# A change to a kernel

A Trainium2 kernel in Tile for eight cores. Each change is traced through the code before it is run; then its result is given, and at the end why.

## The reference

~~~python
import numpy as np
import jax
import jax.numpy as jnp
def _softmax(x, axis=-1):
    return jax.nn.softmax(x, axis=axis)
def _gelu(x):
    return jax.nn.gelu(x, approximate=True)
def _silu(x):
    return jax.nn.silu(x)
def _sigmoid(x):
    return jax.nn.sigmoid(x)
def _layernorm(x, axis=-1, eps=1e-05):
    m = jnp.mean(x, axis=axis, keepdims=True)
    v = jnp.var(x, axis=axis, keepdims=True)
    return (x - m) / jnp.sqrt(v + eps)
def _scatter_add(tgt, idx, src, axis=0):
    return tgt.at[idx].add(src)
def _segment_sum(src, seg, n):
    return jax.ops.segment_sum(src, seg, n)
kernel_name = 'mk_sandwich_d1_jaxref_r4_d23767'
def setup_float32(seed: int=0):
    np.random.seed(seed)
    _w = jnp.asarray
    def _L0_attn_setup():
        import jax, jax.numpy as jnp
        import numpy as np
        def log_g(x):
            return jnp.where(x >= 0, jnp.log(jax.nn.relu(x) + 0.5), -jax.nn.softplus(-x))
        key = jax.random.key(0)
        k1, k2, k3 = jax.random.split(key, 3)
        B, S, D = (4, 1024, 512)
        D_INNER = int(D * 1.5)
        x = jax.random.normal(k1, (B, S, D), dtype=jnp.float32)
        w_hg = jax.random.normal(k2, (D, 2 * D_INNER), dtype=jnp.float32) * D ** (-0.5)
        w_out = jax.random.normal(k3, (D_INNER, D), dtype=jnp.float32) * D_INNER ** (-0.5)
        return {'x': x, 'w_hg': w_hg, 'w_out': w_out}
    _L0_attn_in = _L0_attn_setup()
    def _L0_ffn_setup():
        import jax, jax.numpy as jnp
        import numpy as np
        NUM_EXPERTS = 8
        TOP_K = 2
        EMB = 512
        MLP = 1024
        B, S = (4, 256)
        key = jax.random.key(0)
        ks = jax.random.split(key, 5)
        scale_x = 1.0
        return {'x': jax.random.normal(ks[0], (B, S, EMB), dtype=jnp.float32), 'gate_kernel': jax.random.normal(ks[1], (EMB, NUM_EXPERTS), dtype=jnp.float32) / np.sqrt(EMB), 'w0_kernel': jax.random.normal(ks[2], (NUM_EXPERTS, EMB, MLP), dtype=jnp.float32) / np.sqrt(EMB), 'w1_kernel': jax.random.normal(ks[3], (NUM_EXPERTS, EMB, MLP), dtype=jnp.float32) / np.sqrt(EMB), 'wo_kernel': jax.random.normal(ks[4], (NUM_EXPERTS, MLP, EMB), dtype=jnp.float32) / np.sqrt(MLP)}
    _L0_ffn_in = _L0_ffn_setup()
    _d = {'L0_attn_x': _L0_attn_in['x'], 'L0_attn_w_hg': _L0_attn_in['w_hg'], 'L0_attn_w_out': _L0_attn_in['w_out'], 'L0_ffn_gate_kernel': _L0_ffn_in['gate_kernel'], 'L0_ffn_w0_kernel': _L0_ffn_in['w0_kernel'], 'L0_ffn_w1_kernel': _L0_ffn_in['w1_kernel'], 'L0_ffn_wo_kernel': _L0_ffn_in['wo_kernel']}
    _x0 = _d['L0_attn_x']
    _d['L0_attn_x'] = jax.random.normal(jax.random.fold_in(jax.random.key(0), 1), (2, 1024, 512), dtype=_x0.dtype)
    del _x0
    return _d
def reference_float32(L0_attn_x, L0_attn_w_hg, L0_attn_w_out, L0_ffn_gate_kernel, L0_ffn_w0_kernel, L0_ffn_w1_kernel, L0_ffn_wo_kernel):
    def _L0_attn_ref(x, w_hg, w_out):
        import jax, jax.numpy as jnp
        import numpy as np
        def log_g(x):
            return jnp.where(x >= 0, jnp.log(jax.nn.relu(x) + 0.5), -jax.nn.softplus(-x))
        hg = jnp.einsum('bsd,de->bse', x, w_hg)
        hidden, gate = jnp.split(hg, 2, axis=-1)
        log_coeffs = -jax.nn.softplus(gate)
        log_z = -jax.nn.softplus(-gate)
        log_values = log_z + log_g(hidden)
        a_star = jnp.cumsum(log_coeffs, axis=1)
        log_h = a_star + jax.lax.cumlogsumexp(log_values - a_star, axis=1)
        h = jnp.exp(log_h)
        out = jnp.einsum('bse,ed->bsd', h, w_out)
        return out
    def _L0_ffn_ref(x, gate_kernel, w0_kernel, w1_kernel, wo_kernel):
        import jax, jax.numpy as jnp
        import numpy as np
        NUM_EXPERTS = 8
        TOP_K = 2
        EMB = 512
        MLP = 1024
        B, S = (4, 256)
        gate_logits = jnp.einsum('bsd,de->bse', x, gate_kernel)
        top_k_weights, top_k_indices = jax.lax.top_k(gate_logits, TOP_K)
        top_k_weights = jax.nn.softmax(top_k_weights.astype(jnp.float32), axis=-1).astype(x.dtype)
        one_hot = jax.nn.one_hot(top_k_indices, NUM_EXPERTS, dtype=x.dtype)
        combine = jnp.einsum('bsk,bske->bse', top_k_weights, one_hot)
        h0 = jnp.einsum('bsd,edm->bsem', x, w0_kernel)
        h1 = jnp.einsum('bsd,edm->bsem', x, w1_kernel)
        inter = jax.nn.silu(h0) * h1
        out = jnp.einsum('bse,bsem,emd->bsd', combine, inter, wo_kernel)
        return out
    x = L0_attn_x
    x = x + _layernorm(_L0_attn_ref(_layernorm(x, axis=-1), L0_attn_w_hg, L0_attn_w_out), axis=-1)
    x = x + _layernorm(_L0_ffn_ref(_layernorm(x, axis=-1), L0_ffn_gate_kernel, L0_ffn_w0_kernel, L0_ffn_w1_kernel, L0_ffn_wo_kernel), axis=-1)
    return x
_drawn_inputs = setup_float32
def setup_float32(seed=0):
    import zlib
    import numpy as np
    out = dict(_drawn_inputs(seed))
    spreads = {}
    factors = {}
    for name, (base, spread) in spreads.items():
        noise = np.random.default_rng([zlib.crc32(name.encode()), seed]).standard_normal(out[name].shape)
        drawn = base * np.exp(spread * noise) if base else spread * noise
        out[name] = jnp.asarray(drawn.astype(out[name].dtype))
    for name, factor in factors.items():
        out[name] = (out[name] * factor).astype(out[name].dtype)
    return out
def setup_inputs():
    return {k: jnp.asarray(v).astype(jnp.bfloat16) for k, v in setup_float32(0).items()}
def reference(**inputs):
    out = reference_float32(**{k: v.astype(jnp.float32) for k, v in inputs.items()})
    return jax.tree.map(lambda v: v.astype(jnp.bfloat16), out)
~~~

## The kernel

This version passes the check below.

~~~python
import numpy as np
from concourse import dve_ops, mybir
import concourse.bass as bass
from concourse.libnrt import PhysicalAddress, get_dma_mask_from_physical, logical_to_physical_core_id
BF = mybir.dt.bfloat16
F16 = mybir.dt.float16
F32 = mybir.dt.float32
I32 = mybir.dt.int32
U32 = mybir.dt.uint32
ALU = mybir.AluOpType
ACT = mybir.ActivationFunctionType
ET = mybir.EngineType
RG = [list(range(8))]
EPS = 1e-5
DEPTH = 4
NE = 4
W = 512
BIG = 3.38e38
YW = 768
def input_shard_spec():
    return {
        "L0_attn_x": ("core_a", ("core_b", "hbm"), None),
        "L0_ffn_w0_kernel": ("hbm", None, None),
        "L0_ffn_w1_kernel": ("hbm", None, None),
        "L0_ffn_wo_kernel": ("hbm", None, None),
    }
def kernel(tc, ins, outs):
    nc = tc.nc
    pe = nc.tensor
    x_in = ins["L0_attn_x"]
    whg_in = ins["L0_attn_w_hg"]
    wout_in = ins["L0_attn_w_out"]
    g_in = ins["L0_ffn_gate_kernel"]
    w0_in, w1_in, wo_in = ins["L0_ffn_w0_kernel"], ins["L0_ffn_w1_kernel"], ins["L0_ffn_wo_kernel"]
    out = outs[0]
    ctab = np.zeros((8, 20), np.float32)
    for c in range(8):
        for s in range(8):
            m = 1.0 if (s // 4 == c // 4 and s % 4 < c % 4) else 0.0
            ctab[c, s] = m
            ctab[c, 8 + s] = 1.0 - m
        ctab[c, 16:20] = NE * (c % 2) + np.arange(NE)
    ctab_t = nc.inline_tensor(ctab, name="ctab")
    sb_cm = tc.sbuf_pool(name="sb", bufs=1)
    sb = sb_cm.__enter__()
    at_cm = tc.sbuf_pool(name="at", bufs=1)
    ps_cm = tc.psum_pool(name="ps", bufs=1)
    ps = ps_cm.__enter__()
    at = at_cm.__enter__()
    chain = []
    def load(dst, src):
        d = nc.sync.dma_start(out=dst, in_=src)
        if len(chain) >= DEPTH:
            tc.add_manual_dep(d.ins, chain[-DEPTH].ins.name, mybir.DependencyInfo(mybir.DependencyClass.Sync, mybir.DependencyReason.DATA), reason="pace")
        chain.append(d)
    x_sb = sb.tile([128, 2, 512], BF, name="x_sb")
    nc.sync.dma_start(out=x_sb[:, 0], in_=x_in[0, 0:128])
    nc.scalar.dma_start(out=x_sb[:, 1], in_=x_in[0, 128:256])
    whg = at.tile([128, 4, 1536], BF, name="whg")
    whg_v = whg_in.rearrange("(k p) e -> p k e", p=128)
    for lo in (0, 384):
        nc.sync.dma_start(out=whg[:, :, lo:lo + 384], in_=whg_v[:, :, lo:lo + 384])
        nc.sync.dma_start(out=whg[:, :, 768 + lo:1152 + lo], in_=whg_v[:, :, 768 + lo:1152 + lo])
    wout = at.tile([128, 6, 512], BF, name="wout")
    nc.sync.dma_start(out=wout[:], in_=wout_in.rearrange("(k p) d -> p k d", p=128))
    gk = sb.tile([128, 4, 8], BF, name="gk")
    nc.sync.dma_start(out=gk[:], in_=g_in.rearrange("(k p) e -> p k e", p=128))
    pid = nc.sync.partition_id()
    cm = sb.tile([128, 20], F32, name="cm")
    nc.sync.dma_start(out=cm[:], in_=ctab_t[bass.ds(pid, 1), :].to_broadcast([128, 20]))
    wts, walls = [], []
    for e in range(NE):
        wall = sb.tile([128, 24, 512], BF, name=f"wall_{e}")
        walls.append(wall)
        w0 = wall[:, 0:8].rearrange("p (k a) m -> p k (a m)", a=2)
        w1 = wall[:, 8:16].rearrange("p (k a) m -> p k (a m)", a=2)
        wo = wall[:, 16:24]
        for dst, srcw in ((w0, w0_in[e]), (w1, w1_in[e]), (wo, wo_in[e])):
            n = dst.shape[1]
            sv = srcw.rearrange("(k p) m -> p k m", p=128)
            for q in range(4):
                load(dst[:, q * n // 4:(q + 1) * n // 4], sv[:, q * n // 4:(q + 1) * n // 4])
        wts.append((w0, w1, wo))
    hb = [ps.tile([128, 512], F32, name=f"hb{i}") for i in range(4)]
    yb = [ps.tile([128, 512], F32, name=f"yb{i}") for i in range(2)]
    G = ps.tile([128, 512], F32, name="G")
    CP = ps.tile([128, 512], F32, name="CP")
    H0 = CP[:].bitcast(F16)[:, 0:512].rearrange("p (a b) -> p a b", a=4)
    H = [H0, yb[1][:].bitcast(F16)[:, 0:512].rearrange("p (a b) -> p a b", a=4)]
    zb = sb.tile([128, 512], BF, name="zb")
    nc.vector.memset(zb[:], 0.0)
    def warm(n, rhs):
        for _ in range(n):
            pe.matmul(hb[3][:, 0:rhs.shape[1]], zb[:, 0:128], rhs, start=True, stop=True, skip_group_check=True)
    for z in (G, CP):
        pe.matmul(z[:], zb[:, 0:128], zb[:], start=True, stop=True, skip_group_check=True)
    warm(7, zb[:])
    tiny = sb.tile([128, 1], F32, name="tiny")
    nc.vector.memset(tiny[:], 0.0)
    nc.scalar.activation(tiny[:], tiny[:], ACT.Sigmoid)
    nhalf = sb.tile([128, 1], F32, name="nhalf")
    nc.vector.memset(nhalf[:], -0.5)
    ebase = sb.tile([128, 4], F32, name="ebase")
    nc.vector.memset(ebase[:], float(np.e))
    mone = sb.tile([128, 4], F32, name="mone")
    nc.vector.memset(mone[:], -1.0)
    zeros = sb.tile([128, 256], F32, name="zeros")
    nc.vector.memset(zeros[:], 0.0)
    onesf = sb.tile([128, 9], F32, name="onesf")
    nc.vector.memset(onesf[:], 1.0)
    ones16 = sb.tile([128, 128], F16, name="ones16")
    nc.gpsimd.memset(ones16[:], 1.0)
    id16 = sb.tile([128, 128], F16, name="id16")
    nc.gpsimd.affine_select(out=id16[:], in_=ones16[:], pattern=[[-1, 128]], compare_op=ALU.is_equal, fill=0.0, base=0, channel_multiplier=1)
    ones = sb.tile([128, 128], BF, name="ones")
    nc.gpsimd.memset(ones[:], 1.0)
    tri = sb.tile([128, 128], BF, name="tri")
    nc.gpsimd.affine_select(out=tri[:], in_=ones[:], pattern=[[1, 128]], compare_op=ALU.is_gt, fill=0.0, base=0, channel_multiplier=-1)
    idb = sb.tile([128, 128], BF, name="idb")
    nc.gpsimd.affine_select(out=idb[:], in_=ones[:], pattern=[[-1, 128]], compare_op=ALU.is_equal, fill=0.0, base=0, channel_multiplier=1)
    def rstd(mv, nm):
        rs = sb.tile([128, 1], F32, name=f"rs_{nm}")
        ve = sb.tile([128, 1], F32, name=f"ve_{nm}")
        nc.vector.tensor_scalar(out=ve[:], in0=mv[:, 1:2], scalar1=EPS, scalar2=None, op0=ALU.add)
        nc.gpsimd.tensor_tensor(out=rs[:], in0=ve[:], in1=nhalf[:], op=ALU.pow)
        return rs
    def stats(srcap, nm):
        st = sb.tile([128, 6], F32, name=f"st_{nm}")
        mv = sb.tile([128, 2], F32, name=f"mv_{nm}")
        nc.vector.bn_stats(st[:], srcap)
        nc.vector.bn_aggr(mv[:], st[:])
        return mv, rstd(mv, nm)
    x1s = sb.tile([128, 2, 512], F32, name="x1s")
    x2n = sb.tile([128, 2, 512], F16, name="x2n")
    xpe = sb.tile([128, 2, 512], F16, name="xpe")
    ypo = sb.tile([128, 2, 512], BF, name="ypo")
    ype = sb.tile([128, 2, 512], BF, name="ype")
    xo = sb.tile([128, 2, 512], BF, name="xo")
    every = walls[0][:, 0:16].rearrange("p (r t) d -> p r t d", t=2)
    recv = sb.tile([48, 256], F16, name="recv")
    shift = sb.tile([128, 2], F32, name="shift")
    posm = sb.tile([128, 4, NE], F32, name="posm")
    w12 = sb.tile([128, 4, 2], F32, name="w12")
    slot = sb.tile([128, 4, 2], F32, name="slot")
    cnt_i = sb.tile([1, 16], I32, name="cnt_i")
    off_i = sb.tile([1, 16], I32, name="off_i")
    yp = [[sb.tile([128, 2, YW], BF, name=f"yp{h}{i}") for i in range(2)] for h in range(2)]
    mkz = sb.tile([128, 8, NE], BF, name="mkz")
    nc.vector.memset(mkz[:], 0.0)
    sA = sb.tile([128, 6, 9], F32, name="sA")
    sH = sb.tile([128, 6, 9], F32, name="sH")
    nc.vector.memset(sA[:], 0.0)
    nc.vector.memset(sH[:], 0.0)
    def to_pair(cc, dst, srcap, sem):
        for arm in tc.SwitchCoreId([ET.Pool], n=128):
            pa = PhysicalAddress.from_phys(arm.pa.phys ^ 1)
            cc.remote_dma(dst, srcap, remote_sem=sem, pid=pa.pnc, routing_id=pa.rid, dma_engine_mask=0xFFFF)
        cc.wait_inc(sem, 16, acquire=[dst])
    cc_cm = tc.collective(replica_groups=RG, shared_outs=[recv[:], xpe[:]], sems=3)
    cc = cc_cm.__enter__()
    xnT = at.tile([128, 4, 256], F16, name="xnT")
    for t in range(2):
        mv, rs = stats(x_sb[:, t], f"x{t}")
        xn = sb.tile([128, 512], F16, name=f"xn{t}")
        nc.vector.tensor_scalar(out=xn[:], in0=x_sb[:, t], scalar1=mv[:, 0:1], scalar2=rs[:], op0=ALU.subtract, op1=ALU.mult)
        for k in range(4):
            pe.transpose(H[t][:, k], xn[:, k * 128:(k + 1) * 128], id16[:])
        (nc.scalar.copy if t == 0 else nc.vector.tensor_copy)(xnT[:, :, t * 128:(t + 1) * 128], H[t])
    hl = at.tile([128, 6, 256], F16, name="hl")
    Ac = at.tile([128, 6, 256], F16, name="Ac")
    with tc.sbuf_pool(name="sc", bufs=3) as sc:
        A_, S_, V_ = {}, {}, {}
        def scanA(j):
            nc.vector.tensor_tensor_scan(out=Ac[:, j], data0=A_[j][:], data1=zeros[:], initial=1.0, op0=ALU.mult, op1=ALU.add)
        def scanH(j):
            nc.vector.tensor_tensor_scan(out=hl[:, j], data0=A_[j][:], data1=V_[j][:], initial=0.0, op0=ALU.mult, op1=ALU.add)
        def gv(j):
            hg, sg, g = S_[j]
            if j in VEC:
                nc.vector.scalar_tensor_tensor(out=g[:], in0=hg[:, 0], scalar=0.5, in1=sg[:, 0], op0=ALU.add, op1=ALU.max)
            v = sc.tile([128, 256], F32, name="v")
            nc.gpsimd.tensor_tensor(out=v[:], in0=g[:], in1=sg[:, 1], op=ALU.mult)
            V_[j] = v
        VEC = (0, 4, 5)
        order = {0: ["A0", "g0"], 1: ["A1", "h0"], 2: ["A2", "h1"], 3: ["A3", "h2"], 4: ["g4", "A4"], 5: ["g5", "h3", "A5", "h4", "h5"]}
        with tc.manual_schedule(engines={ET.DVE}):
            for j in range(6):
                hg = hb[j % 4][:].rearrange("p (s c) -> p s c", s=2)
                for s in range(2):
                    for k in range(4):
                        pe.matmul(hg[:, s], whg[:, k, s * 768 + j * 128:s * 768 + (j + 1) * 128], xnT[:, k], start=(k == 0), stop=(k == 3), skip_group_check=True)
                a = sc.tile([128, 256], F32, name="a", bufs=6)
                nc.scalar.activation(a[:], hg[:, 1], ACT.Sigmoid, scale=-1.0)
                A_[j] = a
                sg = sc.tile([128, 2, 256], F32, name="sg")
                g = sc.tile([128, 256], F32, name="g")
                S_[j] = (hg, sg, g)
                if j not in VEC:
                    rl = sc.tile([128, 256], F32, name="rl")
                    ng = sc.tile([128, 256], F32, name="ng")
                    nc.scalar.activation(ng[:], hg[:, 0], ACT.Relu, scale=-1.0)
                    nc.scalar.activation(rl[:], hg[:, 0], ACT.Relu)
                    nc.scalar.activation(sg[:, 1], hg[:, 1], ACT.Sigmoid)
                    nc.scalar.activation(sg[:, 0], ng[:], ACT.Sigmoid, scale=-1.0)
                    nc.gpsimd.tensor_tensor(out=g[:], in0=rl[:], in1=sg[:, 0], op=ALU.add)
                    gv(j)
                else:
                    last_a = nc.scalar.activation(sg[:], hg, ACT.Sigmoid)
                for op in order[j]:
                    {"A": scanA, "h": scanH, "g": gv}[op[0]](int(op[1]))
    pe.transpose(H0[0:6, 0], Ac[:, :, 255], id16[:])
    pe.transpose(H0[0:6, 1], hl[:, :, 255], id16[:])
    endsT = sb.tile([6, 256], F16, name="endsT")
    ecp = nc.vector.tensor_copy(endsT[:], H0[0:6, 0:2].rearrange("p a b -> p (a b)"))
    warm(12, hl[:, 5])
    inc = cc.remote_dma_broadcast_einops(recv[:], endsT[:], remote_sem=cc.sems[0], repeat="R p f -> S (R p) f")
    cc.wait_inc(cc.sems[0], inc, acquire=[recv[:]])
    def later(ins_):
        tc.add_manual_dep(ins_.ins, ecp.ins.name, mybir.DependencyInfo(mybir.DependencyClass.Sync, mybir.DependencyReason.DATA), reason="idle time")
    iota1 = sb.tile([128, 512], F16, name="iota1")
    later(nc.gpsimd.iota(iota1[:], pattern=[[1, 512]], base=1, channel_multiplier=0, allow_small_or_imprecise_dtypes=True))
    sp = nc.scalar.activation(tiny[:], tiny[:], ACT.Silu)
    tc.add_manual_dep(sp.ins, last_a.ins.name, mybir.DependencyInfo(mybir.DependencyClass.Sync, mybir.DependencyReason.DATA), reason="table")
    for q in range(4):
        yz = nc.scalar.copy(yp[q // 2][q % 2][:].rearrange("p d s -> p (d s)").rearrange("p (a b) -> p a b", b=512), zb[:].unsqueeze(1).to_broadcast([128, 3, 512]))
        tc.add_manual_dep(yz.ins, last_a.ins.name, mybir.DependencyInfo(mybir.DependencyClass.Sync, mybir.DependencyReason.DATA), reason="idle time")
    for t in range(2):
        for j in range(6):
            pe.matmul(yb[t][:], hl[:, j, t * 128:(t + 1) * 128], wout[:, j], start=(j == 0), stop=False, skip_group_check=True)
    for i in range(2):
        pe.transpose(H0[:, i, 0:48], recv[:, i * 128:(i + 1) * 128], id16[0:48, 0:48])
    for _ in range(6):
        pe.matmul(hb[3][:], recv[:, 0:128], zb[0:48, :], start=True, stop=True, skip_group_check=True)
    rv = [H0[:, i, 0:48].rearrange("p (r i) -> p i r", r=8) for i in range(2)]
    cm_m = cm[:, 0:8].unsqueeze(1).to_broadcast([128, 6, 8])
    cm_n = cm[:, 8:16].unsqueeze(1).to_broadcast([128, 6, 8])
    nc.vector.tensor_tensor(out=sA[:, :, 1:9], in0=rv[0], in1=cm_n, op=ALU.max)
    nc.vector.tensor_tensor(out=sH[:, :, 1:9], in0=rv[1], in1=cm_m, op=ALU.mult)
    hin = sb.tile([128, 6, 9], F32, name="hin")
    nc.vector.tensor_tensor_scan(out=hin[:].rearrange("p a b -> p (a b)"), data0=sA[:].rearrange("p a b -> p (a b)"), data1=sH[:].rearrange("p a b -> p (a b)"), initial=0.0, op0=ALU.mult, op1=ALU.add)
    Ah = at.tile([128, 6, 256], F16, name="Ah")
    for j in range(6):
        if True:
            nc.vector.tensor_scalar(out=Ah[:, j], in0=Ac[:, j], scalar1=hin[:, j, 8:9], scalar2=None, op0=ALU.mult)
    for t in range(2):
        for j in range(6):
            pe.matmul(yb[t][:], Ah[:, j, t * 128:(t + 1) * 128], wout[:, j], start=False, stop=(j == 5), skip_group_check=True)
    warm(14, Ah[:, 5])
    x2T = at.tile([128, 4, 4, 128], F16, name="x2T")
    lps = [hb[0][:, 0:8], hb[1][:, 0:8], hb[2][:, 0:8], G[:, 0:8]]
    def logits(t, srcap, eng):
        for k in range(4):
            pe.transpose(H[t % 2][:, k], srcap[:, k * 128:(k + 1) * 128], id16[:])
        eng(x2T[:, t], H[t % 2])
        for k in range(4):
            pe.matmul(lps[t], x2T[:, t, k], gk[:, k], start=(k == 0), stop=(k == 3), skip_group_check=True)
    def bn(t, srcap, nm):
        st = sb.tile([128, 6], F32, name=f"st_{nm}{t}")
        nc.vector.bn_stats(st[:], srcap)
        return st
    def ag(t, st, nm):
        mv = sb.tile([128, 2], F32, name=f"mv_{nm}{t}")
        nc.vector.bn_aggr(mv[:], st[:])
        return mv, rstd(mv, f"{nm}{t}")
    def resid(t, rs):
        nc.vector.scalar_tensor_tensor(out=x1s[:, t], in0=yb[t][:], scalar=rs[:], in1=x_sb[:, t], op0=ALU.mult, op1=ALU.add)
    def norm(t, mv2, rs2):
        nc.vector.tensor_scalar(out=x2n[:, t], in0=x1s[:, t], scalar1=mv2[:, 0:1], scalar2=rs2[:], op0=ALU.subtract, op1=ALU.mult)
    with tc.manual_schedule(engines={ET.DVE, ET.Pool}):
        h0 = ag(0, bn(0, yb[0][:], "o"), "o")
        h1 = ag(1, bn(1, yb[1][:], "o"), "o")
        resid(0, h0[1])
        y0 = bn(0, x1s[:, 0], "y")
        resid(1, h1[1])
        y0 = ag(0, y0, "y")
        y1 = ag(1, bn(1, x1s[:, 1], "y"), "y")
        norm(0, *y0)
        norm(1, *y1)
    to_pair(cc, xpe[:, 0], x2n[:, 0], cc.sems[1])
    to_pair(cc, xpe[:, 1], x2n[:, 1], cc.sems[2])
    for t, hh in ((0, h0), (1, h1)):
        nc.gpsimd.tensor_tensor(out=shift[:, t:t + 1], in0=hh[0][:, 0:1], in1=hh[1][:], op=ALU.mult)
    for t in range(2):
        logits(t, x2n[:, t], nc.scalar.copy)
    logits(2, xpe[:, 0], nc.scalar.copy)
    warm(8, x2n[:, 1, 0:256])
    logits(3, xpe[:, 1], nc.vector.tensor_copy)
    for _ in range(1):
        pe.matmul(hb[3][:], x2T[:, 3, 3], zb[:], start=True, stop=True, skip_group_check=True)
    mx = sb.tile([128, 4, 8], F32, name="mx")
    ix = sb.tile([128, 4, 8], U32, name="ix")
    with tc.manual_schedule(engines={ET.DVE}):
        for t in range(3):
            nc.vector.max(mx[:, t], lps[t])
        for t in range(3):
            nc.vector.max_index(ix[:, t], mx[:, t], lps[t])
        nc.vector.max(mx[:, 3], lps[3])
        nc.vector.max_index(ix[:, 3], mx[:, 3], lps[3])
    dd = sb.tile([128, 4], F32, name="dd")
    nc.gpsimd.tensor_tensor(out=dd[:], in0=mx[:, :, 1], in1=mx[:, :, 0], op=ALU.subtract)
    nc.gpsimd.tensor_tensor(out=dd[:], in0=ebase[:], in1=dd[:], op=ALU.pow)
    den = sb.tile([128, 4], F32, name="den")
    nc.gpsimd.tensor_scalar(out=den[:], in0=dd[:], scalar1=1.0, scalar2=None, op0=ALU.add)
    nc.gpsimd.tensor_tensor(out=w12[:, :, 0], in0=den[:], in1=mone[:], op=ALU.pow)
    nc.gpsimd.tensor_tensor(out=w12[:, :, 1], in0=dd[:], in1=w12[:, :, 0], op=ALU.mult)
    mjj = sb.tile([128, 4, 2, NE], BF, name="mjj")
    nc.vector.tensor_tensor(out=mjj[:], in0=cm[:, 16:20].unsqueeze(1).unsqueeze(1).to_broadcast([128, 4, 2, NE]), in1=ix[:, :, 0:2].unsqueeze(3).to_broadcast([128, 4, 2, NE]), op=ALU.is_equal)
    mk = mkz[:, 4:8]
    nc.vector.tensor_tensor(out=mk, in0=mjj[:, :, 0], in1=mjj[:, :, 1], op=ALU.add)
    rp = G[:, 32:56].rearrange("p (t e) -> p t e", t=6)
    for s_ in range(1, 5):
        pe.matmul(rp[:, 0:5], ones[:], mkz[:, 4 - s_:9 - s_], start=(s_ == 1), stop=False, skip_group_check=True)
    pe.matmul(rp[:, 0:4], tri[:], mk, start=False, stop=True, skip_group_check=True)
    for i in range(2):
        pe.matmul(rp[:, 5], ones[:], mk[:, i], start=(i == 0), stop=(i == 1), skip_group_check=True)
    for _ in range(1):
        pe.matmul(hb[3][0:32, :], mkz[:].rearrange("p a b -> p (a b)"), zb[:], start=True, stop=True, skip_group_check=True)
    nc.vector.scalar_tensor_tensor(out=posm[:], in0=rp[:, 0:4], scalar=1.0, in1=mk, op0=ALU.add, op1=ALU.mult)
    nc.vector.tensor_scalar(out=cnt_i[:, 0:4], in0=rp[0:1, 4], scalar1=1.0, scalar2=None, op0=ALU.max)
    rsb = sb.tile([128, 6, NE], F32, name="rsb")
    nc.vector.tensor_copy(rsb[:], rp)
    xt = [x2n[:, 0], x2n[:, 1], xpe[:, 0], xpe[:, 1]]
    cc_cm.__exit__(None, None, None)
    at_cm.__exit__(None, None, None)
    ff_cm = tc.sbuf_pool(name="ff", bufs=2)
    ff = ff_cm.__enter__()
    srs = {}
    def shapes(eng, first, cols, n, top, nm):
        regs = [eng.alloc_register(f"{nm}{i}") for i in range(n)]
        eng.load(regs, cnt_i[0:1, cols:cols + n])
        rs_ = [eng.shape_register(first + i) for i in range(n)]
        cs = [eng.snap(r, donate=True, min_val=1, max_val=top) for r in regs]
        for i in range(0, n, 4):
            eng.move_shape(rs_[i:i + 4], [[(1, c), (1, 1), (1, 1), (1, 1)] for c in cs[i:i + 4]])
        for i, sr in enumerate(rs_):
            srs[eng, first + i] = sr
    def dyn(eng, i, ap):
        return ap.shape_from_register(srs[eng, i])
    shapes(pe, 0, 0, 1, W, "cntp")
    shapes(nc.scalar, 0, 0, 4, W, "cnta")
    gb = [yb[0], yb[1], G, CP]
    lb = hb + [G, CP]
    lbn = [0]
    def onehot(e, t, P):
        o, i = P[t][:], iota1[:]
        if e > 0:
            o, i = dyn(nc.vector, e, o), dyn(nc.vector, e, i)
        nc.vector.tensor_scalar(out=o, in0=i, scalar1=posm[:, t, e:e + 1], scalar2=None, op0=ALU.is_equal)
    def onehots():
        return [ff.tile([128, W], BF, name=f"P{t}") for t in range(4)]
    def gather(e, P, d, xg):
        z = gb[d if e == 0 else d % 2]
        for t in range(4):
            pe.matmul(dyn(pe, e, z[:]), xt[t][:, d * 128:(d + 1) * 128], dyn(pe, e, P[t][:]), start=(t == 0), stop=(t == 3), skip_group_check=True)
        def evac():
            if d % 2 == 0:
                nc.scalar.activation(dyn(nc.scalar, e, xg[:, d]), dyn(nc.scalar, e, z[:]), ACT.Copy)
            else:
                nc.vector.tensor_copy(dyn(nc.vector, e, xg[:, d]), dyn(nc.vector, e, z[:]))
        return evac
    muls = []
    pend = []
    def flush():
        for f in pend:
            f()
        pend.clear()
    def L1(e, xg, fill):
        w0, w1, _ = wts[e]
        hT = ff.tile([128, 8, W], BF, name="hT")
        for m in range(8):
            h = [lb[lbn[0] % 6], lb[(lbn[0] + 1) % 6]]
            lbn[0] += 2
            for s, wt in ((0, w0), (1, w1)):
                for k in range(4):
                    pe.matmul(dyn(pe, e, h[s][:]), wt[:, k, m * 128:(m + 1) * 128], dyn(pe, e, xg[:, k]), start=(k == 0), stop=(k == 3), skip_group_check=True)
            sl_ = ff.tile([128, W], BF, name="sl", bufs=3)
            nc.scalar.activation(dyn(nc.scalar, e, sl_[:]), dyn(nc.scalar, e, h[0][:]), ACT.Silu)
            mul = nc.vector.custom_op(dve_ops.TENSOR_MUL_SAT, out=dyn(nc.vector, e, hT[:, m]), in0=dyn(nc.vector, e, sl_[:]), in1=dyn(nc.vector, e, h[1][:]), s0=BIG, s1=-BIG)
            muls.append(mul)
            flush()
            for f in fill.get(m, ()):
                r_ = f()
                if r_ is not None:
                    pend.append(r_)
        return hT
    def L2(e, hT, d):
        wo = wts[e][2]
        z = yb[d % 2] if e < 3 or d < 2 else (G, CP)[d - 2]
        for k in range(8):
            pe.matmul(dyn(pe, e, z[:]), wo[:, k, d * 128:(d + 1) * 128], dyn(pe, e, hT[:, k]), start=(k == 0), stop=(k == 7), skip_group_check=True)
        def evac():
            cp, off = (nc.scalar.copy, offa) if d % 2 == 0 else (nc.vector.tensor_copy, offv)
            cp(yp[1][d % 2][:, d // 2, bass.ds(off[4 + e], 256)], z[:, bass.ds(off[8 + e], 256)])
            cp(yp[0][d % 2][:, d // 2, bass.ds(off[e], 256)], z[:, 0:256])
        return evac
    P0 = onehots()
    for t in range(4):
        onehot(0, t, P0)
    shapes(nc.vector, 0, 0, 4, W, "cntv")
    xgs = [ff.tile([128, 4, W], BF, name="xg", bufs=4) for _ in range(4)]
    for d in range(4):
        gather(0, P0, d, xgs[0])()
    cx = sb.tile([128, 2, 5], F32, name="cx")
    c0 = sb.tile([128, 2, 5], F32, name="c0")
    nc.vector.memset(c0[:], 1.0)
    nc.vector.memset(c0[:, :, 0:1], 0.0)
    nc.vector.memset(cx[:], 0.0)
    nc.vector.tensor_copy(cx[:, 0, 1:5], rsb[:, 5])
    nc.vector.tensor_tensor(out=cx[:, 1, 1:5], in0=rsb[:, 4], in1=rsb[:, 5], op=ALU.subtract)
    incl = sb.tile([128, 2, 5], F32, name="incl")
    nc.vector.tensor_tensor_scan(out=incl[:].rearrange("p a b -> p (a b)"), data0=c0[:].rearrange("p a b -> p (a b)"), data1=cx[:].rearrange("p a b -> p (a b)"), initial=0.0, op0=ALU.mult, op1=ALU.add)
    nc.vector.tensor_copy(off_i[:, 0:8].rearrange("p (a b) -> p a b", a=2), incl[0:1, :, 0:4])
    nc.vector.tensor_copy(off_i[:, 8:12], rsb[0:1, 5])
    fl = sb.tile([1, 2], F32, name="fl")
    nc.vector.tensor_tensor(out=fl[:, 0:1], in0=incl[0:1, 0, 4:5], in1=incl[0:1, 1, 4:5], op=ALU.max)
    nc.vector.tensor_scalar(out=fl[:, 1:2], in0=fl[:, 0:1], scalar1=384.0, scalar2=511.0, op0=ALU.is_gt, op1=ALU.mult)
    nc.vector.tensor_scalar(out=cnt_i[:, 4:5], in0=fl[:, 1:2], scalar1=1.0, scalar2=None, op0=ALU.add)
    nc.vector.tensor_scalar(out=cnt_i[:, 5:6], in0=fl[:, 1:2], scalar1=127.0 / 511.0, scalar2=1.0, op0=ALU.mult, op1=ALU.add)
    gs = sb.tile([128, 4, NE], F32, name="gs")
    nc.vector.scalar_tensor_tensor(out=gs[:, 0:2], in0=rsb[:, 0:2], scalar=1.0, in1=incl[:, 0, 0:4].unsqueeze(1).to_broadcast([128, 2, NE]), op0=ALU.add, op1=ALU.add)
    bB = sb.tile([128, NE], F32, name="bB")
    nc.vector.tensor_tensor(out=bB[:], in0=incl[:, 1, 0:4], in1=rsb[:, 5], op=ALU.subtract)
    nc.vector.scalar_tensor_tensor(out=gs[:, 2:4], in0=rsb[:, 2:4], scalar=1.0, in1=bB[:].unsqueeze(1).to_broadcast([128, 2, NE]), op0=ALU.add, op1=ALU.add)
    gm = sb.tile([128, 4, 2, NE], F32, name="gm")
    nc.vector.tensor_tensor(out=gm[:], in0=gs[:].unsqueeze(2).to_broadcast([128, 4, 2, NE]), in1=mjj[:], op=ALU.mult)
    nc.vector.reduce_sum(slot[:].unsqueeze(3), gm[:], axis=mybir.AxisListType.X)
    def offsets(eng, cols, n, top, nm):
        rg = [eng.alloc_register(f"{nm}{e}") for e in range(n)]
        eng.load(rg, off_i[0:1, cols:cols + n])
        return [eng.snap(r, donate=True, min_val=0, max_val=top[i // 4]) for i, r in enumerate(rg)]
    offa = offsets(nc.scalar, 0, 12, (512, 512, 256), "offa")
    offv = offsets(nc.vector, 0, 12, (512, 512, 256), "offv")
    C = ff.tile([128, 4, 4, 128], F16, name="C", bufs=1)
    pas = {}
    def cmat(t):
        pa = ff.tile([128, 512], F16, name="pa", bufs=4)
        pb = ff.tile([128, 512], F16, name="pb", bufs=4)
        for j, q in enumerate((pa, pb)):
            nc.vector.tensor_scalar(out=q[:], in0=iota1[:], scalar1=slot[:, t, j:j + 1], scalar2=w12[:, t, j:j + 1], op0=ALU.is_equal, op1=ALU.mult)
        nc.gpsimd.tensor_tensor(out=pa[:], in0=pa[:], in1=pb[:], op=ALU.add)
        pas[t] = pa
    def ctrans(t):
        z = yb[t % 2]
        for q in range(4):
            pe.matmul(z[:, q * 128:(q + 1) * 128], pas[t][:, q * 128:(q + 1) * 128], idb[:], start=True, stop=True, skip_group_check=True)
        return lambda: (nc.scalar.copy if t % 2 == 0 else nc.vector.tensor_copy)(C[:, t].rearrange("p a b -> p (a b)"), z[:])
    hts = []
    shapes(pe, 1, 1, 5, W, "cntq")
    shapes(nc.vector, 4, 4, 1, W, "widv")
    Ps = [P0, onehots(), None, None]
    for t in range(4):
        onehot(1, t, Ps[1])
    ysl = walls[1][:, 0:8].rearrange("p (h s) d -> p h s d", h=2)
    acc = [z[:] for z in hb]
    def ytrans(h, sl, z):
        for d in range(4):
            o, i = z[:, d * 128:(d + 1) * 128], idb[:]
            if sl == 3:
                o, i = dyn(pe, 5, o), dyn(pe, 5, i)
            pe.matmul(o, yp[h][d % 2][:, d // 2, sl * 128:(sl + 1) * 128], i, start=True, stop=True, skip_group_check=True)
        if sl == 3:
            nc.vector.tensor_copy(dyn(nc.vector, 4, ysl[:, h, sl]), dyn(nc.vector, 4, z[:]))
        else:
            (nc.scalar.copy if sl % 2 == 0 else nc.vector.tensor_copy)(ysl[:, h, sl], z[:])
    def combine(t):
        for sl in range(4):
            o, r = acc[t], ysl[:, t // 2, sl]
            if sl == 3:
                o, r = dyn(pe, 4, o), dyn(pe, 4, r)
            pe.matmul(o, C[:, t, sl], r, start=(sl == 0), stop=False, skip_group_check=True)
    def idadd(t):
        pe.matmul(acc[t], idb[:], ype[:, t], start=False, stop=True, skip_group_check=True)
    with tc.manual_schedule(engines={ET.PE, ET.DVE, ET.Activation}):
        for e in range(4):
            fill = {m: [] for m in range(8)}
            if e < 3:
                for d in range(4):
                    fill[d + (3 if e == 0 else 0)].append(lambda e=e, d=d: gather(e + 1, Ps[e + 1], d, xgs[e + 1]))
            if e > 0:
                for d in range(4):
                    fill[d + (0 if e == 3 else 4)].append(lambda e=e, d=d: L2(e - 1, hts[e - 1], d))
            if e < 2:
                Ps[e + 2] = onehots()
                for t in range(4):
                    fill[4 + t].append(lambda e=e, t=t: onehot(e + 2, t, Ps[e + 2]))
            if e == 2:
                c2_cm = tc.collective(replica_groups=RG, shared_outs=[ype[:], walls[0][:]], sems=10)
                c2 = c2_cm.__enter__()
                for t in range(4):
                    fill[2 * t].append(lambda t=t: cmat((t + 2) % 4))
            if e == 3:
                for t in range(4):
                    fill[4 + t].append(lambda t=t: ctrans((t + 2) % 4))
            hts.append(L1(e, xgs[e], fill))
        flush()
        for d in range(4):
            L2(3, hts[3], d)()
        for sl in range(4):
            ytrans(1, sl, (hb[0], hb[1], yb[0], yb[1])[sl])
        combine(2)
        nc.scalar.copy(ypo[:, 0], acc[2])
        for sl in range(4):
            ytrans(0, sl, (G, CP, yb[0], yb[1])[sl])
        combine(0)
        combine(3)
        nc.scalar.copy(ypo[:, 1], acc[3])
    to_pair(c2, ype[:, 0], ypo[:, 0], c2.sems[0])
    to_pair(c2, ype[:, 1], ypo[:, 1], c2.sems[1])
    with tc.manual_schedule(engines={ET.PE}):
        idadd(0)
        combine(1)
        idadd(1)
    ov = out.rearrange("b (q t p) d -> p (b q) t d", t=2, p=128)
    with tc.manual_schedule(engines={ET.DVE}):
        fs_, nbs, x2s = [], [], []
        def fnb(t):
            nb = sb.tile([128, 1], F32, name=f"nb{t}")
            nc.vector.scalar_tensor_tensor(out=nb[:], in0=fs_[t][0][:, 0:1], scalar=fs_[t][1][:], in1=shift[:, t:t + 1], op0=ALU.mult, op1=ALU.add)
            nbs.append(nb)
        def fx2(t):
            x2 = ff.tile([128, 512], F32, name="x2")
            nc.vector.scalar_tensor_tensor(out=x2[:], in0=acc[t], scalar=fs_[t][1][:], in1=x1s[:, t], op0=ALU.mult, op1=ALU.add)
            x2s.append(x2)
        def fxo(t):
            nc.vector.tensor_scalar(out=xo[:, t], in0=x2s[t][:], scalar1=nbs[t][:], scalar2=None, op0=ALU.subtract)
        for t in range(2):
            fs_.append(ag(t, bn(t, acc[t], "f"), "f"))
            fnb(t)
            fx2(t)
            fxo(t)
    for t in range(2):
        for arm in tc.SwitchCoreId([ET.Pool, ET.SP, ET.Activation], n=512):
            lgc = arm.logical
            r = lgc % 8
            par = arm.pa.node_id & 1
            phys = [logical_to_physical_core_id(lgc - r + q, par, trn_type="TRN2") for q in range(8)]
            bits = [bin(get_dma_mask_from_physical(phys[q], phys[0])).count("1") for q in range(1, 8)]
            if r:
                pa_ = PhysicalAddress.from_phys(phys[0], node_id=arm.pa.node_id)
                c2.remote_dma(every[:, r, t], xo[:, t], remote_sem=c2.sems[2 + 4 * t + r // 2], pid=pa_.pnc, routing_id=pa_.rid, dma_engine_mask=get_dma_mask_from_physical(arm.pa.phys, phys[0]))
            else:
                nc.sync.dma_start(out=ov[:, 0, t], in_=xo[:, t])
                for q in range(4):
                    lo = max(2 * q, 1)
                    c2.wait_inc(c2.sems[2 + 4 * t + q], sum(bits[lo - 1:2 * q + 1]), acquire=[every[:, lo:2 * q + 2, t]])
                    (nc.sync if q < 2 else nc.scalar).dma_start(out=ov[:, lo:2 * q + 2, t], in_=every[:, lo:2 * q + 2, t])
    c2_cm.__exit__(None, None, None)
    ff_cm.__exit__(None, None, None)
    ps_cm.__exit__(None, None, None)
    sb_cm.__exit__(None, None, None)
~~~

## The check

Each version is built for the chip and then run in the instruction-level simulator with its race detector on. The run must end, and the outputs must be finite and agree with the reference within bounds. A version can fail by a data race, a semaphore race, a deadlock, NaN or inf, wrong values, a read of memory that it has not written, or a refusal by the build. The simulator fills memory that was never written with NaN and refuses most reads of bytes that still belong to an earlier tile. Tile gives a tile its slot at its first write; tiles of one tag take their slots in the order in which the code first writes them, while other ready work may be reordered; a deadlock over slots is found when the kernel is built. The race detector takes semaphore waits and drains, with what follows from them, as order. Queue order serves between TensorE's matmuls and transposes, except in the row-tile case below; on another engine it does not order a compute instruction's write after an earlier compute instruction's read, whatever the distance. It also counts as data races, when nothing orders them, two engines on one PSUM bank and 32-partition quadrant, reads included; two matmuls from different row tiles of one tiling mode into one bank and quadrant; and two Pool instructions in which different Q7 cores both read or both write the same 16 partitions, the cores being counted from each operand's start partition. A wait on an engine's compute instruction covers its earlier compute instructions. Most reads of SBUF or PSUM bytes last written under another tensor's name are refused, padding included.

## Change 1, to the kernel above

~~~diff
--- before.py
+++ after.py
@@ -138,6 +138,8 @@
     xo = sb.tile([128, 2, 512], BF, name="xo")
     every = walls[0][:, 0:16].rearrange("p (r t) d -> p r t d", t=2)
     recv = sb.tile([48, 256], F16, name="recv")
+    lgm = sb.tile([128, 2, 8], F32, name="lgm")
+    lgo = sb.tile([128, 2, 8], F32, name="lgo")
     shift = sb.tile([128, 2], F32, name="shift")
     posm = sb.tile([128, 4, NE], F32, name="posm")
     w12 = sb.tile([128, 4, 2], F32, name="w12")
@@ -156,7 +158,7 @@
             pa = PhysicalAddress.from_phys(arm.pa.phys ^ 1)
             cc.remote_dma(dst, srcap, remote_sem=sem, pid=pa.pnc, routing_id=pa.rid, dma_engine_mask=0xFFFF)
         cc.wait_inc(sem, 16, acquire=[dst])
-    cc_cm = tc.collective(replica_groups=RG, shared_outs=[recv[:], xpe[:]], sems=3)
+    cc_cm = tc.collective(replica_groups=RG, shared_outs=[recv[:], xpe[:], lgo[:]], sems=4)
     cc = cc_cm.__enter__()
     xnT = at.tile([128, 4, 256], F16, name="xnT")
     for t in range(2):
@@ -246,14 +248,17 @@
         for j in range(6):
             pe.matmul(yb[t][:], Ah[:, j, t * 128:(t + 1) * 128], wout[:, j], start=False, stop=(j == 5), skip_group_check=True)
     warm(14, Ah[:, 5])
-    x2T = at.tile([128, 4, 4, 128], F16, name="x2T")
-    lps = [hb[0][:, 0:8], hb[1][:, 0:8], hb[2][:, 0:8], G[:, 0:8]]
-    def logits(t, srcap, eng):
+    x2T = at.tile([128, 2, 4, 128], F16, name="x2T")
+    TB = [z[:].bitcast(F16)[:, 0:256].rearrange("p (a b) -> p a b", a=2) for z in (CP, G, hb[0], hb[1])]
+    def logits(t):
+        lp = (hb[2], yb[0])[t][:, 0:8]
+        for h in range(2):
+            for k in range(2):
+                pe.transpose(TB[2 * t + h][:, k], x2n[:, t, (2 * h + k) * 128:(2 * h + k + 1) * 128], id16[:])
+            (nc.scalar.copy if h == 0 else nc.vector.tensor_copy)(x2T[:, t, 2 * h:2 * h + 2], TB[2 * t + h])
         for k in range(4):
-            pe.transpose(H[t % 2][:, k], srcap[:, k * 128:(k + 1) * 128], id16[:])
-        eng(x2T[:, t], H[t % 2])
-        for k in range(4):
-            pe.matmul(lps[t], x2T[:, t, k], gk[:, k], start=(k == 0), stop=(k == 3), skip_group_check=True)
+            pe.matmul(lp, x2T[:, t, k], gk[:, k], start=(k == 0), stop=(k == 3), skip_group_check=True)
+        nc.scalar.copy(lgm[:, t], lp)
     def bn(t, srcap, nm):
         st = sb.tile([128, 6], F32, name=f"st_{nm}{t}")
         nc.vector.bn_stats(st[:], srcap)
@@ -281,21 +286,15 @@
     for t, hh in ((0, h0), (1, h1)):
         nc.gpsimd.tensor_tensor(out=shift[:, t:t + 1], in0=hh[0][:, 0:1], in1=hh[1][:], op=ALU.mult)
     for t in range(2):
-        logits(t, x2n[:, t], nc.scalar.copy)
-    logits(2, xpe[:, 0], nc.scalar.copy)
-    warm(8, x2n[:, 1, 0:256])
-    logits(3, xpe[:, 1], nc.vector.tensor_copy)
-    for _ in range(1):
-        pe.matmul(hb[3][:], x2T[:, 3, 3], zb[:], start=True, stop=True, skip_group_check=True)
+        logits(t)
+    to_pair(cc, lgo[:], lgm[:], cc.sems[3])
+    warm(6, x2n[:, 1, 0:256])
     mx = sb.tile([128, 4, 8], F32, name="mx")
     ix = sb.tile([128, 4, 8], U32, name="ix")
-    with tc.manual_schedule(engines={ET.DVE}):
-        for t in range(3):
-            nc.vector.max(mx[:, t], lps[t])
-        for t in range(3):
-            nc.vector.max_index(ix[:, t], mx[:, t], lps[t])
-        nc.vector.max(mx[:, 3], lps[3])
-        nc.vector.max_index(ix[:, 3], mx[:, 3], lps[3])
+    for t in range(4):
+        lg = (lgm if t < 2 else lgo)[:, t % 2]
+        nc.vector.max(mx[:, t], lg)
+        nc.vector.max_index(ix[:, t], mx[:, t], lg)
     dd = sb.tile([128, 4], F32, name="dd")
     nc.gpsimd.tensor_tensor(out=dd[:], in0=mx[:, :, 1], in1=mx[:, :, 0], op=ALU.subtract)
     nc.gpsimd.tensor_tensor(out=dd[:], in0=ebase[:], in1=dd[:], op=ALU.pow)
@@ -338,8 +337,9 @@
         return ap.shape_from_register(srs[eng, i])
     shapes(pe, 0, 0, 1, W, "cntp")
     shapes(nc.scalar, 0, 0, 4, W, "cnta")
-    gb = [yb[0], yb[1], G, CP]
-    lb = hb + [G, CP]
+    aux = [yb[0], yb[1], G, CP]
+    axn = [0]
+    lb = hb
     lbn = [0]
     def onehot(e, t, P):
         o, i = P[t][:], iota1[:]
@@ -348,8 +348,11 @@
         nc.vector.tensor_scalar(out=o, in0=i, scalar1=posm[:, t, e:e + 1], scalar2=None, op0=ALU.is_equal)
     def onehots():
         return [ff.tile([128, W], BF, name=f"P{t}") for t in range(4)]
+    def bank():
+        axn[0] += 1
+        return aux[axn[0] % 4]
     def gather(e, P, d, xg):
-        z = gb[d if e == 0 else d % 2]
+        z = bank()
         for t in range(4):
             pe.matmul(dyn(pe, e, z[:]), xt[t][:, d * 128:(d + 1) * 128], dyn(pe, e, P[t][:]), start=(t == 0), stop=(t == 3), skip_group_check=True)
         def evac():
@@ -368,7 +371,7 @@
         w0, w1, _ = wts[e]
         hT = ff.tile([128, 8, W], BF, name="hT")
         for m in range(8):
-            h = [lb[lbn[0] % 6], lb[(lbn[0] + 1) % 6]]
+            h = [lb[lbn[0] % 4], lb[(lbn[0] + 1) % 4]]
             lbn[0] += 2
             for s, wt in ((0, w0), (1, w1)):
                 for k in range(4):
@@ -385,51 +388,63 @@
         return hT
     def L2(e, hT, d):
         wo = wts[e][2]
-        z = yb[d % 2] if e < 3 or d < 2 else (G, CP)[d - 2]
+        z = bank()
         for k in range(8):
             pe.matmul(dyn(pe, e, z[:]), wo[:, k, d * 128:(d + 1) * 128], dyn(pe, e, hT[:, k]), start=(k == 0), stop=(k == 7), skip_group_check=True)
-        def evac():
+        def evac(regions=(1, 0)):
             cp, off = (nc.scalar.copy, offa) if d % 2 == 0 else (nc.vector.tensor_copy, offv)
-            cp(yp[1][d % 2][:, d // 2, bass.ds(off[4 + e], 256)], z[:, bass.ds(off[8 + e], 256)])
-            cp(yp[0][d % 2][:, d // 2, bass.ds(off[e], 256)], z[:, 0:256])
+            if 1 in regions:
+                cp(yp[1][d % 2][:, d // 2, bass.ds(off[4 + e], 256)], z[:, bass.ds(off[8 + e], 256)])
+            if 0 in regions:
+                cp(yp[0][d % 2][:, d // 2, bass.ds(off[e], 256)], z[:, 0:256])
         return evac
     P0 = onehots()
     for t in range(4):
         onehot(0, t, P0)
     shapes(nc.vector, 0, 0, 4, W, "cntv")
     xgs = [ff.tile([128, 4, W], BF, name="xg", bufs=4) for _ in range(4)]
+    g0 = [bank() for _ in range(4)]
+    for t in range(4):
+        for d in range(4):
+            pe.matmul(dyn(pe, 0, g0[d][:]), xt[t][:, d * 128:(d + 1) * 128], dyn(pe, 0, P0[t][:]), start=(t == 0), stop=(t == 3), skip_group_check=True)
     for d in range(4):
-        gather(0, P0, d, xgs[0])()
-    cx = sb.tile([128, 2, 5], F32, name="cx")
-    c0 = sb.tile([128, 2, 5], F32, name="c0")
-    nc.vector.memset(c0[:], 1.0)
-    nc.vector.memset(c0[:, :, 0:1], 0.0)
-    nc.vector.memset(cx[:], 0.0)
-    nc.vector.tensor_copy(cx[:, 0, 1:5], rsb[:, 5])
-    nc.vector.tensor_tensor(out=cx[:, 1, 1:5], in0=rsb[:, 4], in1=rsb[:, 5], op=ALU.subtract)
+        nc.scalar.activation(dyn(nc.scalar, 0, xgs[0][:, d]), dyn(nc.scalar, 0, g0[d][:]), ACT.Copy)
     incl = sb.tile([128, 2, 5], F32, name="incl")
-    nc.vector.tensor_tensor_scan(out=incl[:].rearrange("p a b -> p (a b)"), data0=c0[:].rearrange("p a b -> p (a b)"), data1=cx[:].rearrange("p a b -> p (a b)"), initial=0.0, op0=ALU.mult, op1=ALU.add)
-    nc.vector.tensor_copy(off_i[:, 0:8].rearrange("p (a b) -> p a b", a=2), incl[0:1, :, 0:4])
-    nc.vector.tensor_copy(off_i[:, 8:12], rsb[0:1, 5])
-    fl = sb.tile([1, 2], F32, name="fl")
-    nc.vector.tensor_tensor(out=fl[:, 0:1], in0=incl[0:1, 0, 4:5], in1=incl[0:1, 1, 4:5], op=ALU.max)
-    nc.vector.tensor_scalar(out=fl[:, 1:2], in0=fl[:, 0:1], scalar1=384.0, scalar2=511.0, op0=ALU.is_gt, op1=ALU.mult)
-    nc.vector.tensor_scalar(out=cnt_i[:, 4:5], in0=fl[:, 1:2], scalar1=1.0, scalar2=None, op0=ALU.add)
-    nc.vector.tensor_scalar(out=cnt_i[:, 5:6], in0=fl[:, 1:2], scalar1=127.0 / 511.0, scalar2=1.0, op0=ALU.mult, op1=ALU.add)
-    gs = sb.tile([128, 4, NE], F32, name="gs")
-    nc.vector.scalar_tensor_tensor(out=gs[:, 0:2], in0=rsb[:, 0:2], scalar=1.0, in1=incl[:, 0, 0:4].unsqueeze(1).to_broadcast([128, 2, NE]), op0=ALU.add, op1=ALU.add)
-    bB = sb.tile([128, NE], F32, name="bB")
-    nc.vector.tensor_tensor(out=bB[:], in0=incl[:, 1, 0:4], in1=rsb[:, 5], op=ALU.subtract)
-    nc.vector.scalar_tensor_tensor(out=gs[:, 2:4], in0=rsb[:, 2:4], scalar=1.0, in1=bB[:].unsqueeze(1).to_broadcast([128, 2, NE]), op0=ALU.add, op1=ALU.add)
-    gm = sb.tile([128, 4, 2, NE], F32, name="gm")
-    nc.vector.tensor_tensor(out=gm[:], in0=gs[:].unsqueeze(2).to_broadcast([128, 4, 2, NE]), in1=mjj[:], op=ALU.mult)
-    nc.vector.reduce_sum(slot[:].unsqueeze(3), gm[:], axis=mybir.AxisListType.X)
+    def prep_offsets():
+        cx = sb.tile([128, 2, 5], F32, name="cx")
+        c0 = sb.tile([128, 2, 5], F32, name="c0")
+        nc.vector.memset(c0[:], 1.0)
+        nc.vector.memset(c0[:, :, 0:1], 0.0)
+        nc.vector.memset(cx[:], 0.0)
+        nc.vector.tensor_copy(cx[:, 0, 1:5], rsb[:, 5])
+        nc.vector.tensor_tensor(out=cx[:, 1, 1:5], in0=rsb[:, 4], in1=rsb[:, 5], op=ALU.subtract)
+        nc.vector.tensor_tensor_scan(out=incl[:].rearrange("p a b -> p (a b)"), data0=c0[:].rearrange("p a b -> p (a b)"), data1=cx[:].rearrange("p a b -> p (a b)"), initial=0.0, op0=ALU.mult, op1=ALU.add)
+        nc.vector.tensor_copy(off_i[:, 0:8].rearrange("p (a b) -> p a b", a=2), incl[0:1, :, 0:4])
+        nc.vector.tensor_copy(off_i[:, 8:12], rsb[0:1, 5])
+        fl = sb.tile([1, 2], F32, name="fl")
+        nc.vector.tensor_tensor(out=fl[:, 0:1], in0=incl[0:1, 0, 4:5], in1=incl[0:1, 1, 4:5], op=ALU.max)
+        nc.vector.tensor_scalar(out=fl[:, 1:2], in0=fl[:, 0:1], scalar1=384.0, scalar2=511.0, op0=ALU.is_gt, op1=ALU.mult)
+        nc.vector.tensor_scalar(out=cnt_i[:, 4:5], in0=fl[:, 1:2], scalar1=1.0, scalar2=None, op0=ALU.add)
+        nc.vector.tensor_scalar(out=cnt_i[:, 5:6], in0=fl[:, 1:2], scalar1=127.0 / 511.0, scalar2=1.0, op0=ALU.mult, op1=ALU.add)
+    def prep_slots():
+        gs = sb.tile([128, 4, NE], F32, name="gs")
+        nc.vector.scalar_tensor_tensor(out=gs[:, 0:2], in0=rsb[:, 0:2], scalar=1.0, in1=incl[:, 0, 0:4].unsqueeze(1).to_broadcast([128, 2, NE]), op0=ALU.add, op1=ALU.add)
+        bB = sb.tile([128, NE], F32, name="bB")
+        nc.vector.tensor_tensor(out=bB[:], in0=incl[:, 1, 0:4], in1=rsb[:, 5], op=ALU.subtract)
+        nc.vector.scalar_tensor_tensor(out=gs[:, 2:4], in0=rsb[:, 2:4], scalar=1.0, in1=bB[:].unsqueeze(1).to_broadcast([128, 2, NE]), op0=ALU.add, op1=ALU.add)
+        gm = sb.tile([128, 4, 2, NE], F32, name="gm")
+        nc.vector.tensor_tensor(out=gm[:], in0=gs[:].unsqueeze(2).to_broadcast([128, 4, 2, NE]), in1=mjj[:], op=ALU.mult)
+        nc.vector.reduce_sum(slot[:].unsqueeze(3), gm[:], axis=mybir.AxisListType.X)
     def offsets(eng, cols, n, top, nm):
         rg = [eng.alloc_register(f"{nm}{e}") for e in range(n)]
         eng.load(rg, off_i[0:1, cols:cols + n])
         return [eng.snap(r, donate=True, min_val=0, max_val=top[i // 4]) for i, r in enumerate(rg)]
-    offa = offsets(nc.scalar, 0, 12, (512, 512, 256), "offa")
-    offv = offsets(nc.vector, 0, 12, (512, 512, 256), "offv")
+    offa, offv = [], []
+    def prep_regs():
+        offa.extend(offsets(nc.scalar, 0, 12, (512, 512, 256), "offa"))
+        offv.extend(offsets(nc.vector, 0, 12, (512, 512, 256), "offv"))
+        shapes(pe, 1, 1, 5, W, "cntq")
+        shapes(nc.vector, 4, 4, 1, W, "widv")
     C = ff.tile([128, 4, 4, 128], F16, name="C", bufs=1)
     pas = {}
     def cmat(t):
@@ -440,16 +455,12 @@
         nc.gpsimd.tensor_tensor(out=pa[:], in0=pa[:], in1=pb[:], op=ALU.add)
         pas[t] = pa
     def ctrans(t):
-        z = yb[t % 2]
+        z = bank()
         for q in range(4):
             pe.matmul(z[:, q * 128:(q + 1) * 128], pas[t][:, q * 128:(q + 1) * 128], idb[:], start=True, stop=True, skip_group_check=True)
         return lambda: (nc.scalar.copy if t % 2 == 0 else nc.vector.tensor_copy)(C[:, t].rearrange("p a b -> p (a b)"), z[:])
     hts = []
-    shapes(pe, 1, 1, 5, W, "cntq")
-    shapes(nc.vector, 4, 4, 1, W, "widv")
     Ps = [P0, onehots(), None, None]
-    for t in range(4):
-        onehot(1, t, Ps[1])
     ysl = walls[1][:, 0:8].rearrange("p (h s) d -> p h s d", h=2)
     acc = [z[:] for z in hb]
     def ytrans(h, sl, z):
@@ -479,6 +490,12 @@
             if e > 0:
                 for d in range(4):
                     fill[d + (0 if e == 3 else 4)].append(lambda e=e, d=d: L2(e - 1, hts[e - 1], d))
+            if e == 0:
+                fill[0].append(prep_offsets)
+                for t in range(4):
+                    fill[1].append(lambda t=t: onehot(1, t, Ps[1]))
+                fill[2].append(prep_regs)
+                fill[7].append(prep_slots)
             if e < 2:
                 Ps[e + 2] = onehots()
                 for t in range(4):
@@ -493,17 +510,20 @@
                     fill[4 + t].append(lambda t=t: ctrans((t + 2) % 4))
             hts.append(L1(e, xgs[e], fill))
         flush()
-        for d in range(4):
-            L2(3, hts[3], d)()
+        ev = [L2(3, hts[3], d) for d in range(4)]
+        for f in ev:
+            f((1,))
         for sl in range(4):
-            ytrans(1, sl, (hb[0], hb[1], yb[0], yb[1])[sl])
+            ytrans(1, sl, (hb[0], hb[1], bank(), bank())[sl])
+        for f in ev:
+            f((0,))
         combine(2)
         nc.scalar.copy(ypo[:, 0], acc[2])
+        combine(3)
+        nc.vector.tensor_copy(ypo[:, 1], acc[3])
         for sl in range(4):
-            ytrans(0, sl, (G, CP, yb[0], yb[1])[sl])
+            ytrans(0, sl, bank())
         combine(0)
-        combine(3)
-        nc.scalar.copy(ypo[:, 1], acc[3])
     to_pair(c2, ype[:, 0], ypo[:, 0], c2.sems[0])
     to_pair(c2, ype[:, 1], ypo[:, 1], c2.sems[1])
     with tc.manual_schedule(engines={ET.PE}):
~~~

### Trace

1. The diff, hunk by hunk:
 - New `lgm` and `lgo`, each [128,2,8] F32. `lgo` joins `shared_outs`, and `sems` goes from 3 to 4.
 - `x2T` shrinks to two row blocks. `TB` gives F16 views of CP, G, hb[0], hb[1]. Logits go to hb[2] and yb[0], then to `lgm`.
 - A third `to_pair` on sems[3]. `max`/`max_index` read SBUF. The manual DVE schedule there goes.
 - `gb` becomes the rotation `aux`/`bank()`, and `lb` becomes the four hb banks.
 - Gather 0 is unrolled with t outermost and evacuated on Activation only.
 - Offsets, slots and registers become `prep_*`, run from expert 0's `fill`. The expert 1 one-hots move there too.
 - `ctrans` and `L2` take `bank()`, and `evac` takes `regions`.
 - The tail splits the last evacuation into region 1, then region 0, around `ytrans(1, ...)`.

2. Pair exchange. Do rows 2 and 3 still mean the partner's tokens? `lgo` receives the partner's `lgm`, made from the partner's `x2n` and the same `gk`. Previously the same transposed product was formed from `xpe`, so the values match. `lgm` is written by `nc.scalar.copy(lgm[:, t], lp)` for t=0 and 1 before `to_pair(cc, lgo[:], lgm[:], cc.sems[3])`. Index 3 is legal with four semaphores. The wait for 16 carries `acquire=[dst]`, which orders the readers of `lgo`.

3. Logit banks. t=0 uses CP, G and hb[2]; t=1 uses hb[0], hb[1] and yb[0]. yb[0] is last needed by `resid(0)`, whose result leads through `norm` to `x2n`, which the t=1 transposes need. `TB` spans 256 F16, which is F32 columns 0 to 127, so TB[1] overlaps `rp = G[:,32:56]`. The mask for `rp` comes through `ix`, `max`, `lgm` and `x2T`, so the DVE copy out of TB[1] comes first by data. The first `rp` matmul has `start=True`, and the Trainium skill states that such a matmul clears the bank's bits and overwrites, so no F16 residue is added.

4. `x2T[:, t]` now takes only t=0,1, matching its size 2. The removed matmul on `x2T[:, 3, 3]` went with it. `max` has SBUF inputs of eight elements, the width it had in PSUM. Without the manual schedule, the order follows data from `lgm` and `lgo` through `mx` to `ix`.

5. Rotation at the start. `axn` is raised before use, so `g0` is yb[1], G, CP, yb[0]. The unrolled loop opens four groups, one per bank, so no `start` clears another group's bits. P0[t] is used in production order, and all four are evacuated by `nc.scalar.activation` with `srs[scalar, 0]`, loaded by "cnta".

6. Could L2 read unwritten columns, since `z[:, 0:256]` is read in full while the matmul fills only the count? G and CP were filled by the `zb` matmuls, and yb[0], yb[1] by the 512-wide wout products. Old F16 pairs seen as F32 are finite, since an all-ones F32 exponent would need an F16 infinity or NaN. Their slots are overwritten by the next expert or meet zero rows of `C`. No NaN comes of this.

7. Moved preparation. `cnt_i[:, 4:6]` and `off_i` are written in `prep_offsets` at e=0, m=0. `prep_regs` loads them at m=2. The first `dyn(pe, 1, ...)` is in `gather(1)` at m=3. `onehot(1)` at m=1 needs vector register 1, already loaded by "cntv". `offa`/`offv` are first indexed by an evacuation in e=1. `slot` is written at e=0, m=7, and read by `cmat` in e=2. PE's register load waits on DVE work queued after the m=0 product, which needs only earlier PE work, so no cycle shows. Each helper returns None, so nothing false enters `pend`.

8. Rotation in the expert loop. Each m takes one bank and its evacuation is flushed one m later, in e=1 (gathers m=0..3, L2 m=4..7) and e=3 (L2, then `ctrans`) alike. A bank returns four calls later, after its flush in code order. L1 alternates hb[0],hb[1] and hb[2],hb[3], each pair read by its own Silu and product.

9. The tail. Let n be `axn` after the last `ctrans`; `flush()` empties `pend`. `ev = [L2(3, hts[3], d) for d in range(4)]` takes aux indices n+1, n+2, n+3, n+4, one per d, all four banks. Each closure keeps its `z`. `f((1,))` reads region 1 only. Then runs `ytrans(1, sl, (hb[0], hb[1], bank(), bank())[sl])`. Are those banks free? The region 0 copies come after this loop.

10. The tuple is rebuilt every trip, so both `bank()` calls run each time:
 - sl=0: calls n+5, n+6; uses hb[0].
 - sl=1: calls n+7, n+8; uses hb[1].
 - sl=2: calls n+9, n+10; uses n+9, congruent to n+1, the bank of L2's d=0.
 - sl=3: calls n+11, n+12; uses n+12, congruent to n+4, the bank of d=3.

 At sl=2, `ytrans` writes `z[:, d * 128:(d + 1) * 128]` for d=0..3 with `start=True`, which is all 512 columns.

11. Next comes `f((0,))` for d=0: `cp(yp[0][d % 2][:, d // 2, bass.ds(off[e], 256)], z[:, 0:256])`. It reads a bank now holding transposed region 1 slots, not expert 3's output. Do the dependencies save it? PE and Activation are held to code order, and the read follows the overwrite in code order, so tracking makes the copy wait for the overwrite. That is a fully ordered read of the wrong data. For d=3, sl=3 writes at least columns 0 and 128 of the range read (all if the wide flag is set).

12. Does it reach the output? `yp[0]` at `off[3]` holds expert 3's first-half slots for features 0 to 127. `ytrans(0, ...)` transposes them, `combine(0)` and `combine(1)` weight them by `C` with the tokens' gates, and the result goes through `fnb`, `fx2` and `fxo`. Where this core's tokens route to its fourth expert, about a quarter of the features get an unrelated slot's values, at ordinary magnitude. The layernorm statistics of those rows shift too.

13. Rest of the tail. `combine(3)` before `ytrans(0, ...)` is sound, since `t // 2` is 1 and half 1 of `ysl` is complete. `ytrans(0, sl, bank())` follows every region 0 copy.

14. Weighing. No race, hang, NaN or space fault is found ahead of the tail. The overwrite of L2's d=0 bank before its region 0 copy is certain on every schedule, because code order fixes it. The forecast is finite but wrong outputs.

Verdict before the run: it gives wrong values (chance of passing: 3 in 100).

### Result

The version gave wrong values.

~~~text
AssertionError: relative error 6.227087e-02 > 2e-2
assert 0.0622708688117345 < 0.02
~~~

## Trying a fix

Steps 10 to 12 found it: `ytrans(1, ...)` overwrites the banks of `L2(3, ...)` for d=0 and d=3 before `f((0,))`, likely the whole 6.227087e-02 against 2e-2. The repair needs staging outside `aux`; evacuating region 0 first would undo the intended split.

~~~diff
--- before.py
+++ after.py
@@ -515,5 +515,5 @@
             f((1,))
         for sl in range(4):
-            ytrans(1, sl, (hb[0], hb[1], bank(), bank())[sl])
+            ytrans(1, sl, hb[sl])
         for f in ev:
             f((0,))
~~~

The four `aux` banks now keep expert 3's output until `f((0,))`, and `ytrans(0, ...)` then takes each once. All four `hb` banks are idle, since L2 needs every L1 product. New is that `combine(2)` and `combine(3)` reuse hb[2] and hb[3], but each needs the staged slots copied out first, so no cycle appears. No space is added. A second numeric fault under the first remains possible but unlikely. Chance of passing: 90 in 100.

The patched version passed the check.

The run confirms that the patch cures the fault: region 0 is now copied from undisturbed banks, and the split evacuation stays. It was not run on a chip. The first matmul of `combine(2)` must now wait for the copy out of hb[2]. `combine(3)` gains no wait in effect: it follows `combine(2)` in PE's code order, and the last matmul of `combine(2)` already needs the copy out of hb[3]. No hunk was tested alone, and that the overwrite made up the whole error is borne out only by the pass.

## Why change 1 failed

The rule comes from the code: `evac` reads the PSUM tile `z` kept in its closure, so that bank must hold `L2`'s output until the last copy from it. `bank()` only counts; it does not know which banks still await a copy.

The kernel before the change also transposed into yb[0] and yb[1], but `L2(3, hts[3], d)()` had copied both regions first.

A chip would be harmed too: the code's order puts the overwrite before the copy, so correct waits deliver the wrong data.

The trace in hindsight. Step 10 decided it by evaluating both `bank()` calls on every trip; steps 11 and 12 carried the stale read to the output. A recount of `axn` gives n = 32 (4+4+8+8+8), so `L2` takes calls 33 to 36, which are yb[1], G, CP and yb[0]. The transposes use calls 41 and 44, yb[1] and yb[0], the banks of d=0 and d=3, as the trace says. The columns in step 11 also hold: with the narrow flag, `sl=3` writes one column per 128-column block, hence columns 0 and 128 of the range read.

One link in step 3 is wrong: `resid(0)` leads through `norm(0)` to `x2n[:, 0]`, while the t=1 transposes read `x2n[:, 1]`, which comes from `resid(1)`. Its conclusion that yb[0] is free still holds, since `resid(0)` stands before `resid(1)` in the manual DVE order and the logits write to yb[0] is a tracked write after that read. The verdict does not rest on this link.

The patched version differs from the failing one in the bank choice of `ytrans(1, ...)` alone. It passed the check with the exchange, logit banks, moved preparation and rotation of steps 2 to 8 in place, and no second fault showed.

To carry over. When a PSUM evacuation is split in two and fixed banks become a rotating allocator, list every allocator call between the halves, counting calls in a tuple rebuilt each trip, and check that no returned bank still awaits its second copy.
